# Deeper ring of one-hot rows between VectorE and TensorE in the GNN edge counting, with the buffers moved

A Trainium2 kernel in raw Bass, reviewed for correctness before it was run.

## The reference

~~~python
import numpy as np
import jax
import jax.numpy as jnp
def _softmax(x, axis=-1):
    return jax.nn.softmax(x, axis=axis)
def _gelu(x):
    return jax.nn.gelu(x, approximate=True)
def _silu(x):
    return jax.nn.silu(x)
def _sigmoid(x):
    return jax.nn.sigmoid(x)
def _layernorm(x, axis=-1, eps=1e-05):
    m = jnp.mean(x, axis=axis, keepdims=True)
    v = jnp.var(x, axis=axis, keepdims=True)
    return (x - m) / jnp.sqrt(v + eps)
def _scatter_add(tgt, idx, src, axis=0):
    return tgt.at[idx].add(src)
def _segment_sum(src, seg, n):
    return jax.ops.segment_sum(src, seg, n)
kernel_name = 'mk_gps_d1_gnn_r8_34173e'
def setup_inputs(seed: int=0):
    np.random.seed(seed)
    _w = jnp.asarray
    def _rec_inputs():
        import jax
        import jax.numpy as jnp
        _gk = jax.random.key(seed)
        x = -8.776e-05 + 1 * jax.random.normal(jax.random.fold_in(_gk, 1), (1250, 512), jnp.float32)
        src = jax.random.randint(jax.random.fold_in(_gk, 2), (20000,), 0, 1250, jnp.int32)
        dst = jnp.minimum((1250 * jax.random.uniform(jax.random.fold_in(_gk, 3), (20000,)) ** 2.0).astype(jnp.int32), 9999)
        _o = jnp.argsort(dst, stable=True)
        src = src[_o]
        dst = dst[_o]
        return (x, src, dst)
    x, src, dst = _rec_inputs()
    def _L0_gnn_setup():
        import jax, jax.numpy as jnp
        import numpy as np
        N_NODES = 1250
        N_EDGES = 20000
        D_IN = 512
        D_OUT = 512
        LEAKY_SLOPE = 0.01
        EPS = 1e-12
        key = jax.random.key(seed)
        k1, k2, k3, k4, k5, k6 = jax.random.split(key, 6)
        x = jax.random.normal(k1, (N_NODES, D_IN), dtype=jnp.float32)
        src = jax.random.randint(k2, (N_EDGES,), 0, N_NODES, dtype=jnp.int64)
        dst = jax.random.randint(k3, (N_EDGES,), 0, N_NODES, dtype=jnp.int64)
        scale = 1.0 / np.sqrt(D_IN)
        W_self = jax.random.normal(k4, (D_IN, D_OUT), dtype=jnp.float32) * scale
        W_neigh = jax.random.normal(k5, (D_IN, D_OUT), dtype=jnp.float32) * scale
        b = jax.random.normal(k6, (D_OUT,), dtype=jnp.float32) * scale
        return {'x': x, 'src': src, 'dst': dst, 'W_self': W_self, 'W_neigh': W_neigh, 'b': b}
    _L0_gnn_all = _L0_gnn_setup()
    _L0_gnn_in = {k: v for k, v in _L0_gnn_all.items() if k in ('W_self', 'W_neigh', 'b')}
    del _L0_gnn_all
    def _L0_mix_setup():
        import jax, jax.numpy as jnp
        import numpy as np
        B, N, C = (8, 1024, 512)
        H = 8
        D = C // H
        EPS = 1e-06
        def _linear_attention(q, k, v):
            qf = jax.nn.elu(q) + 1.0
            kf = jax.nn.elu(k) + 1.0
            kv = jnp.einsum('bhnd,bhne->bhde', kf, v)
            z = jnp.einsum('bhnd,bhd->bhn', qf, kf.sum(axis=2))
            out = jnp.einsum('bhnd,bhde->bhne', qf, kv) / (z[..., None] + EPS)
            return out
        key = jax.random.key(seed)
        k1, k2, k3, k4 = jax.random.split(key, 4)
        x = jax.random.normal(k1, (B, N, C), dtype=jnp.float32)
        w_qkv = jax.random.normal(k2, (C, 3 * C), dtype=jnp.float32) * (1.0 / np.sqrt(C))
        w_proj = jax.random.normal(k3, (C, C), dtype=jnp.float32) * (1.0 / np.sqrt(C))
        b_proj = jax.random.normal(k4, (C,), dtype=jnp.float32) * 0.01
        return {'x': x, 'w_qkv': w_qkv, 'w_proj': w_proj, 'b_proj': b_proj}
    _L0_mix_all = _L0_mix_setup()
    _L0_mix_in = {k: v for k, v in _L0_mix_all.items() if k in ('w_qkv', 'w_proj', 'b_proj')}
    del _L0_mix_all
    def _L0_ffn_setup():
        import jax, jax.numpy as jnp
        import numpy as np
        DIM = 512
        FFN_DIM = 1408
        GROUP = 128
        EPS = 1e-05
        def _quantize_weight(w, group_size):
            o, i = w.shape
            wg = w.reshape(o, i // group_size, group_size)
            scale = jnp.mean(jnp.abs(wg), axis=-1, keepdims=True) + EPS
            wq = jnp.clip(jnp.round(wg / scale), -1.0, 1.0) * scale
            return wq.reshape(o, i)
        def _bitlinear(x, w, group_size=GROUP):
            wq = w + jax.lax.stop_gradient(_quantize_weight(w, group_size) - w)
            return jnp.einsum('bsd,fd->bsf', x, wq)
        key = jax.random.key(seed)
        k_x, k_g, k_u, k_d = jax.random.split(key, 4)
        x = jax.random.normal(k_x, (8, 512, DIM), dtype=jnp.float32)
        sd_in = 1.0 / np.sqrt(DIM)
        sd_ffn = 1.0 / np.sqrt(FFN_DIM)
        w_gate = jax.random.normal(k_g, (FFN_DIM, DIM), dtype=jnp.float32) * sd_in
        w_up = jax.random.normal(k_u, (FFN_DIM, DIM), dtype=jnp.float32) * sd_in
        w_down = jax.random.normal(k_d, (DIM, FFN_DIM), dtype=jnp.float32) * sd_ffn
        return {'x': x, 'w_gate': w_gate, 'w_up': w_up, 'w_down': w_down}
    _L0_ffn_all = _L0_ffn_setup()
    _L0_ffn_in = {k: v for k, v in _L0_ffn_all.items() if k in ('w_gate', 'w_up', 'w_down')}
    del _L0_ffn_all
    return {'x': x, 'src': src, 'dst': dst, 'L0_gnn_W_self': _L0_gnn_in['W_self'], 'L0_gnn_W_neigh': _L0_gnn_in['W_neigh'], 'L0_gnn_b': _L0_gnn_in['b'], 'L0_mix_w_qkv': _L0_mix_in['w_qkv'], 'L0_mix_w_proj': _L0_mix_in['w_proj'], 'L0_mix_b_proj': _L0_mix_in['b_proj'], 'L0_ffn_w_gate': _L0_ffn_in['w_gate'], 'L0_ffn_w_up': _L0_ffn_in['w_up'], 'L0_ffn_w_down': _L0_ffn_in['w_down']}
def reference(x, src, dst, L0_gnn_W_self, L0_gnn_W_neigh, L0_gnn_b, L0_mix_w_qkv, L0_mix_w_proj, L0_mix_b_proj, L0_ffn_w_gate, L0_ffn_w_up, L0_ffn_w_down):
    import jax
    import jax.numpy as jnp
    def _L0_gnn_ref(x, src, dst, W_self, W_neigh, b):
        import jax, jax.numpy as jnp
        import numpy as np
        N_NODES = 1250
        N_EDGES = 20000
        D_IN = 512
        D_OUT = 512
        LEAKY_SLOPE = 0.01
        EPS = 1e-12
        msg_sum = jax.ops.segment_sum(x[src], dst, num_segments=N_NODES)
        deg = jax.ops.segment_sum(jnp.ones((src.shape[0],), x.dtype), dst, num_segments=N_NODES)
        neigh = msg_sum / jnp.maximum(deg, 1.0)[:, None]
        h = x @ W_self + neigh @ W_neigh + b
        h = jnp.where(h >= 0, h, LEAKY_SLOPE * h)
        norm = jnp.sqrt(jnp.sum(h * h, axis=1, keepdims=True))
        return h / jnp.maximum(norm, EPS)
    def _L0_mix_ref(x, w_qkv, w_proj, b_proj):
        import jax, jax.numpy as jnp
        import numpy as np
        B, N, C = (8, 1024, 512)
        H = 8
        D = C // H
        EPS = 1e-06
        def _linear_attention(q, k, v):
            qf = jax.nn.elu(q) + 1.0
            kf = jax.nn.elu(k) + 1.0
            kv = jnp.einsum('bhnd,bhne->bhde', kf, v)
            z = jnp.einsum('bhnd,bhd->bhn', qf, kf.sum(axis=2))
            out = jnp.einsum('bhnd,bhde->bhne', qf, kv) / (z[..., None] + EPS)
            return out
        b, n, c = x.shape
        qkv = x @ w_qkv
        qkv = qkv.reshape(b, n, 3, H, D).transpose(2, 0, 3, 1, 4)
        q, k, v = (qkv[0], qkv[1], qkv[2])
        attn = _linear_attention(q, k, v)
        y = attn.transpose(0, 2, 1, 3).reshape(b, n, c)
        return y @ w_proj + b_proj
    def _L0_ffn_ref(x, w_gate, w_up, w_down):
        import jax, jax.numpy as jnp
        import numpy as np
        DIM = 512
        FFN_DIM = 1408
        GROUP = 128
        EPS = 1e-05
        def _quantize_weight(w, group_size):
            o, i = w.shape
            wg = w.reshape(o, i // group_size, group_size)
            scale = jnp.mean(jnp.abs(wg), axis=-1, keepdims=True) + EPS
            wq = jnp.clip(jnp.round(wg / scale), -1.0, 1.0) * scale
            return wq.reshape(o, i)
        def _bitlinear(x, w, group_size=GROUP):
            wq = w + jax.lax.stop_gradient(_quantize_weight(w, group_size) - w)
            return jnp.einsum('bsd,fd->bsf', x, wq)
        gate = _bitlinear(x, w_gate)
        up = _bitlinear(x, w_up)
        h = jax.nn.silu(gate) * up
        return _bitlinear(h, w_down)
    xn = _layernorm(x, axis=-1)
    x = x + _L0_gnn_ref(xn, src, dst, L0_gnn_W_self, L0_gnn_W_neigh, L0_gnn_b) + _L0_mix_ref(xn[None], L0_mix_w_qkv, L0_mix_w_proj, L0_mix_b_proj)[0]
    x = x + _L0_ffn_ref(_layernorm(x, axis=-1)[None], L0_ffn_w_gate, L0_ffn_w_up, L0_ffn_w_down)[0]
    return x
_drawn_inputs = setup_inputs
def setup_inputs(seed=0):
    import zlib
    import numpy as np
    out = dict(_drawn_inputs(seed))
    spreads = {}
    factors = {'L0_gnn_W_neigh': 4.58, 'L0_gnn_b': 8.0, 'L0_mix_b_proj': 5.95}
    for name, (base, spread) in spreads.items():
        noise = np.random.default_rng([zlib.crc32(name.encode()), seed]).standard_normal(out[name].shape)
        drawn = base * np.exp(spread * noise) if base else spread * noise
        out[name] = jnp.asarray(drawn.astype(out[name].dtype))
    for name, factor in factors.items():
        out[name] = (out[name] * factor).astype(out[name].dtype)
    return out
~~~

## The kernel before

This version passed the check below.

Parts that the change does not touch are left out, as marked.

~~~python
from contextlib import ExitStack
import concourse.bass as bass
from concourse import mybir
F32 = mybir.dt.float32
F32R = mybir.dt.float32r
F16 = mybir.dt.float16
I32 = mybir.dt.int32
ALU = mybir.AluOpType
ACT = mybir.ActivationFunctionType
AX_X = mybir.AxisListType.X
P = 128
N = 1250
D = 512
KC = D // P
NT = (N + P - 1) // P
ROWS = [min(P, N - i * P) for i in range(NT)]
CHUNKS = [(0, 512), (512, 1024), (1024, N)]
CH = len(CHUNKS)
TILES_PER_CHUNK = 512 // P
HEAD = 64
EDGES = 20000
UNIT = 250
UK = UNIT // 2
UNITS = EDGES // UNIT
SRC_W = NT * P
FFN = 1408
FT = FFN // P
UNITS_W = 3 * FT
LN_EPS = 1e-5
Q_EPS = 1e-5
Z_EPS = 1e-6
NORM_EPS = 1e-12
SLOPE = 0.01
BIG = 999.0
PASSES = [(0, 0), (0, 1), (1, 0)]
def gnn_mix_ffn_kernel(nc, x, src, dst, W_self, W_neigh, b, w_qkv, w_proj, b_proj, w_gate, w_up, w_down, out):
    ctx = ExitStack()
    with ctx:
        arena = 16512
        def at(name, shape, dt, offset):
            return nc.alloc_sbuf_tensor_at(name, shape, dt, offset=arena + offset)
        def sem(name):
            return ctx.enter_context(nc.semaphore(name))
        x_sb = at("x_sb", [P, NT, D], F32, 0)
        XT = 20480
        xnT = [at("xnT_h", [P, KC, N], F32R, XT), at("xnT_l", [P, KC, N], F32R, XT + 20000)]
        wdT = [[None] * FT, [None] * FT]
        WB = 60544
        raw_w = at("raw_w", [P, 2, KC, D], F32, WB)
        WS = WB + 16384
        w_hl = [[at(f"w_{'hl'[q]}{s}", [P, KC, D], F32R, WS + 16384 * s + 8192 * q) for q in (0, 1)] for s in range(3)]
        R1 = WS + 3 * 16384
        yT = [at("yT_h", [P, KC, N], F32R, R1), at("yT_l", [P, KC, N], F32R, R1 + 20000)]
        pn = [at("pn_h", [P, NT, D], F32R, R1), at("pn_l", [P, NT, D], F32R, R1 + 20480)]
        R2 = R1 + 40960
        qfT = at("qfT", [P, KC, N], F32, R2)
        self_sb = at("self_sb", [P, NT, D], F32, R2)
        iota = at("iota", [P, SRC_W], F16, WS)
        zero16 = at("zero16", [P, 512], F16, WS + 2560)
        src_hot = at("src_hot", [P, 2, SRC_W], F16, WS + 3584)
        dst_hot = at("dst_hot", [P, 2, P], F16, WS + 8704)
        cnt_sb = at("cnt_sb", [P, SRC_W], F32, WS + 9216)
        cnt = [at("cnt_h", [P, NT, P], F32R, WS + 16384), at("cnt_l", [P, NT, P], F32R, WS + 21504)]
        hT = [at("hT_h", [P, FT, N], F32R, WB), at("hT_l", [P, FT, N], F32R, WB + 55008)]
        WT = WB + 2 * 55008
        C0 = R2 + 20480
        guT = [[at(f"guT_{'hl'[q]}{s}", [P, KC, P], F32R, WT + 4096 * s + 2048 * q) for q in (0, 1)] for s in range(4)]
        first_at = [[WB + 10240, WB + 12288], [WB + 14336, C0 + 6144]]
        guT0 = [[at(f"guT0_{'hl'[q]}{s}", [P, KC, P], F32R, first_at[s][q]) for q in (0, 1)] for s in (0, 1)]
        for j in range(FT):
            base = XT + 4096 * j if j < 9 else WT + 4096 * (j - 9)
            for q in (0, 1):
                wdT[q][j] = at(f"wdT_{'hl'[q]}{j}", [P, D], F32R, base + 2048 * q)
        ex = at("ex", [P, 2, D], F32, C0)
        vx = at("vx", [P, 2, KC, P + 2], F32, C0 + 4096)
        kvb = at("kvb", [P, KC, P + 2], F32, C0 + 4096)
        xn = at("xn", [P, 2, D], F32, C0 + 8256)
        kf = at("kf", [P, 2, D], F32, C0 + 12352)
        C1 = C0 + 16448
        b_bc = at("b_bc", [P, D], F32, C1)
        bp_bc = at("bp_bc", [P, D], F32, C1 + 2048)
        raw_f = at("raw_f", [P, 3, KC, P], F32, C0)
        q_f = at("q_f", [P, 2, KC, P], F32, C1)
        edge = at("edge", [P, 2, 2, UNITS], F32, C1 + 4096)
        ident = at("ident", [P, P], F32, C1 + 5376)
        small = C1 + 5888
        stats = at("stats", [P, 2, 6], F32, small)
        mv = at("mv", [P, NT, 2], F32, small + 64)
        rstd = at("rstd", [P, NT], F32, small + 160)
        mv2 = at("mv2", [P, 2, 2], F32, small + 224)
        col = at("col", [P, 16], F32, small + 256)
        scal = at("scal", [P, 2, 3, KC], F32, small + 320)
        rdeg = at("rdeg", [P, NT], F32, small + 416)
        eps_c = at("eps_c", [P, 1], F32, small + 480)
        rz = at("rz", [P, 2, KC, 2], F32, small + 640)
        act_f = [at(f"act_f{n}", [P, 512], F32, offset)
                 for n, offset in enumerate((C0 + 12352, small + 704, C0 + 10304))]
        E0 = R1 + 20480
        edge_i = at("edge_i", [UNITS, 2, UNIT], I32, E0)
        edge_f = at("edge_f", [UNITS, 2, UNIT], F32, E0 + 2048)
        rng = at("rng", [UNITS, 2], F32, E0 + 4096)
        win = at("win", [NT, 6, UNITS], F32, E0 + 4160)
        wcol = at("wcol", [NT, 8], F32, E0 + 6144)
        prefix = at("prefix", [NT, NT + 1], F32, E0 + 6208)
        unit_m = at("unit_m", [NT, 2, UNITS], F32, E0 + 6272)
        thr = at("thr", [NT, 1], F32, E0 + 6976)
        wrow = at("wrow", [1, 2, 16], F32, E0 + 7008)
        wreg = at("wreg", [1, 2, 16], I32, small + 512)
        ps = ctx.enter_context(nc.psum_tensor("ps", [P, 8, 512], F32))
        x_in = [sem(f"x_in{g}") for g in range(4)]
        raw_in = [sem(f"raw_in{s}") for s in range(2)]
        bias_in = sem("bias_in")
        edge_in = sem("edge_in")
        consts = sem("consts")
        eps_set = sem("eps_set")
        stat_done = sem("stat_done")
        std_done = sem("std_done")
# ... lines 118 to 131 left out
        e_f32 = sem("e_f32")
        e_t, e_copied, e_bc, e_win, e_row, e_reg = (sem("e_t"), sem("e_copied"), sem("e_bc"), sem("e_win"),
                                                   sem("e_row"), sem("e_reg"))
        q_done, qf_ready = sem("q_done"), sem("qf_ready")
# ... lines 136 to 140 left out
        gnn_const = sem("gnn_const")
        hot_free = sem("hot_free")
        hot_ready = sem("hot_ready")
        a_done = sem("a_done")
        a_copied, deg_ready = sem("a_copied"), sem("deg_ready")
# ... lines 146 to 159 left out
        X_LOADS = [(0, 2), (2, 6), (6, NT - 1), (NT - 1, NT)]
        STAT_GROUPS = [(0, 2), (2, 6), (6, NT)]
        K_, V_, Q_, PROJ_, NEIGH_, SELF_ = range(6)
        W_BLOCKS = [w_qkv[:, D:2 * D], w_qkv[:, 2 * D:3 * D], w_qkv[:, 0:D], w_proj, W_neigh, W_self]
        def w_of(block, q):
            return w_hl[block % 3][q]
        T_BANK, K_BANK, V_BANK, ACC_BANK = 0, 2, 4, 6
        ATT_BANK = 4
        A_BANK, MSG_BANK, AT_BANK = 5, 2, 3
        PE_GU = 2
        def cols(i):
            return slice(i * P, i * P + ROWS[i])
        def counts_ps(width):
            return ps[:, A_BANK:A_BANK + 3, :].rearrange("p b n -> p (b n)")[:, 0:width]
        DEG = N
        AT_GROUPS = [(0, 4), (4, 8), (8, NT)]
        def head_rows(i, width):
            bank = ATT_BANK + 2 * (i % 2)
            return ps[0:ROWS[i], bank:bank + 2, :].rearrange("p b (h n) -> p (b h) n", h=2)[:, :, 0:width]
        def ffn_weight(u):
            if u < 2 * FT:
                w = (w_gate, w_up)[u % 2]
                return w[(u // 2) * P:(u // 2 + 1) * P, :].rearrange("p (k n) -> p k n", k=KC)
            j = u - 2 * FT
            return w_down.rearrange("(c p) f -> p c f", p=P)[:, :, j * P:(j + 1) * P]
        def gu_T(u, q):
            return guT0[u][q] if u < 2 else guT[u % 4][q]
        def ffn_weight_T(u, q):
            if u < 2 * FT:
                return gu_T(u, q)[:, :, :]
            return wdT[q][u - 2 * FT][:, :].rearrange("p (c n) -> p c n", c=KC)
        ATT_LAG, YT_LAG = 5, 7
        MIX_LAG = CH * KC
        def unit_of(i, offset):
            return nc.s_assert_within(i + offset, 0, UNITS - 1, skip_runtime_bounds_check_because=
                                      "a window's first unit is at least 0 and its last at most the last unit")
        DOWN_A = 6
        LEAD = 2
        block = ctx.enter_context(nc.Block())
        @block.sync
        def _(sp):
            def load_x(g):
                i0, i1 = X_LOADS[g]
                if i1 < NT:
                    sp.dma_start(x_sb[:, i0:i1, :], x[i0 * P:i1 * P, :].rearrange("(i p) n -> p i n", p=P)
                                 ).then_inc(x_in[g], 16)
                else:
                    sp.dma_start(x_sb[0:ROWS[-1], i0, :], x[i0 * P:N, :]).then_inc(x_in[g], 16)
            def load_w(blk):
                sp.dma_start(raw_w[:, blk % 2], W_BLOCKS[blk].rearrange("(k p) n -> p k n", p=P)
                             ).then_inc(raw_in[blk % 2], 16)
            load_x(0)
            load_w(K_)
            load_w(V_)
            for g in range(1, len(X_LOADS)):
                load_x(g)
            sp.dma_start(bp_bc[:, :], b_proj.partition_broadcast(P)).then_inc(bias_in, 16)
            sp.dma_start(b_bc[:, :], b.partition_broadcast(P)).then_inc(bias_in, 16)
            sp.dma_start(edge_i[:, 0, :], src.rearrange("(m e) -> m e", e=UNIT)).then_inc(edge_in, 16)
            sp.dma_start(edge_i[:, 1, :], dst.rearrange("(m e) -> m e", e=UNIT)).then_inc(edge_in, 16)
            for blk in range(2, 6):
                if blk == 2:
                    sp.wait_ge(wk_ready, 1)
                else:
                    sp.wait_ge(w_ready, blk - 2)
                load_w(blk)
            sp.wait_ge(s_done, NT)
            for u in range(UNITS_W):
                if u >= 3:
                    sp.wait_ge(q_ready, u - 2)
# ... lines 230 to 235 left out
        def _(pool):
            steps = [0]
            def step(ins):
                steps[0] += 1
                ins.then_inc(pool_step, 1)
                pool.wait_ge(pool_step, steps[0])
            step(pool.iota(ident[:, :], pattern=[[1, P]], base=0, channel_multiplier=-1,
                           allow_small_or_imprecise_dtypes=True))
            pool.tensor_scalar(ident[:, :], ident[:, :], 0.0, None, ALU.is_equal).then_inc(consts, 1)
            pool.memset(vx[:, :, :, P:P + 2], 1.0).then_inc(consts, 1)
            step(pool.iota(prefix[:, :], pattern=[[1, NT + 1]], base=0, channel_multiplier=-1,
                           allow_small_or_imprecise_dtypes=True))
            pool.tensor_scalar(prefix[:, :], prefix[:, :], 0.0, None, ALU.is_gt).then_inc(consts, 1)
            pool.iota(thr[:, :], pattern=[[0, 1]], base=0, channel_multiplier=P,
                      allow_small_or_imprecise_dtypes=True).then_inc(consts, 1)
            pool.iota(unit_m[:, 0, :], pattern=[[1, UNITS]], base=-int(BIG), channel_multiplier=0,
                      allow_small_or_imprecise_dtypes=True).then_inc(consts, 1)
            pool.iota(unit_m[:, 1, :], pattern=[[1, UNITS]], base=1, channel_multiplier=0,
                      allow_small_or_imprecise_dtypes=True).then_inc(consts, 1)
            def w_low(blk):
                pool.wait_ge(wh_ready, blk + 1)
# ... lines 257 to 270 left out
            pool.wait_ge(w_used, 4)
            pool.iota(iota[:, :], pattern=[[1, SRC_W]], base=0, channel_multiplier=0,
                      allow_small_or_imprecise_dtypes=True).then_inc(gnn_const, 1)
            pool.memset(zero16[:, :], 0.0).then_inc(gnn_const, 1)
            pool.memset(src_hot[:, :, N:SRC_W], 1.0).then_inc(gnn_const, 1)
            def quant_diff(u):
                pool.wait_ge(qa_ready, u + 1)
# ... lines 278 to 293 left out
        def _(act):
# ... lines 295 to 313 left out
            def v_copy(i):
# ... lines 315 to 320 left out
                act.activation(vx[0:r, i % 2, :, 0:P],
                               ps[0:r, V_BANK + i % 2, :].rearrange("p (h n) -> p h n", h=KC),
                               ACT.Copy).then_inc(v_ready, 1)
            act.wait_ge(eps_set, 1)
# ... lines 325 to 352 left out
            for i in range(NT):
                r = ROWS[i]
                act.wait_ge(p_done, i + 1)
                act.activation(pn[0][0:r, i, :], ps[0:r, V_BANK + i % 2, :], ACT.Copy).then_inc(ph_ready, 1)
            def counts_copy(d):
                act.wait_ge(a_done, d + 1)
# ... lines 359 to 415 left out
        def _(dve):
# ... lines 417 to 442 left out
            def k_feature(i):
                r = ROWS[i]
                dve.wait_ge(ek_ready, i + 1)
                step(dve.tensor_scalar(ex[0:r, i % 2], ex[0:r, i % 2], 1.0, None, ALU.min))
                if i >= 2:
                    dve.wait_ge(acc_done, i - 1)
# ... lines 449 to 456 left out
            one_over_std(0)
            layer_norm(0)
            layer_norm(1)
            dve.wait_ge(wh_ready, 1)
            dve.tensor_tensor(w_of(K_, 1)[:, :, :], raw_w[:, 0], w_of(K_, 0)[:, :, :].bitcast(F32),
                              ALU.subtract).then_inc(wk_ready, 1)
            low_T(0, th_ready, xnT, xnT_ready)
            low_T(1, th_ready, xnT, xnT_ready)
            stats_of(1)
            one_over_std(1)
            layer_norm(2)
            layer_norm(3)
            stats_of(2)
            one_over_std(2)
            for s in range(2, NT + 2):
                if s < NT:
                    low_T(s, th_ready, xnT, xnT_ready)
                if s + 2 < NT:
                    layer_norm(s + 2)
                k_feature(s - 2)
            dve.wait_ge(edge_in, 32)
            step(dve.tensor_copy(edge_f[:, :, :], edge_i[:, :, :]))
            dve.tensor_reduce(rng[:, 0:1], edge_f[:, 1, :], AX_X, ALU.min)
            dve.tensor_reduce(rng[:, 1:2], edge_f[:, 1, :], AX_X, ALU.max).then_inc(e_f32, 1)
            dve.wait_ge(acc_done, NT)
            dve.wait_ge(kv_zero, 1)
            acc = ps[:, ACC_BANK:ACC_BANK + 2, :].rearrange("p b (h n) -> p (b h) n", h=2)
            for h in range(2):
                part = slice(HEAD * h, HEAD * h + HEAD)
                dve.tensor_copy(kvb[part, :, part], acc[part, :, part])
                dve.tensor_copy(kvb[part, :, P + h:P + h + 1], acc[part, :, P:P + 1]).then_inc(kvb_ready, 1)
            dve.wait_ge(e_t, 1)
            dve.tensor_copy(edge[0:UK, :, :, :].rearrange("p a k m -> p (a k m)"),
                            ps[0:UK, V_BANK, 0:4 * UNITS]).then_inc(e_copied, 1)
            dve.wait_ge(e_bc, 1)
            dve.wait_ge(consts, 6)
            lowest, highest = ps[0:NT, V_BANK + 1, 0:UNITS], ps[0:NT, V_BANK + 1, UNITS:2 * UNITS]
            step(dve.tensor_scalar(wcol[:, 0:1], thr[:, :], float(P), None, ALU.add))
            step(dve.tensor_scalar(win[:, 0, :], highest, thr[:, 0:1], None, ALU.is_ge))
            step(dve.scalar_tensor_tensor(out=win[:, 1, :], in0=lowest, scalar=wcol[:, 0:1], in1=win[:, 0, :],
                                          op0=ALU.is_lt, op1=ALU.mult))
            step(dve.tensor_tensor(win[:, 2, :], win[:, 1, :], unit_m[:, 0, :], ALU.mult))
            step(dve.tensor_tensor(win[:, 3, :], win[:, 1, :], unit_m[:, 1, :], ALU.mult))
            step(dve.tensor_reduce(wcol[:, 1:2], win[:, 2, :], AX_X, ALU.min))
            step(dve.tensor_reduce(wcol[:, 2:3], win[:, 3, :], AX_X, ALU.max))
            step(dve.tensor_scalar(wcol[:, 3:4], wcol[:, 1:2], BIG, float(UNITS - 1), ALU.add, ALU.min))
            step(dve.tensor_tensor(wcol[:, 4:5], wcol[:, 2:3], wcol[:, 3:4], ALU.subtract))
            dve.tensor_scalar(wcol[:, 5:6], wcol[:, 4:5], 1.0, None, ALU.max).then_inc(e_win, 1)
            def windows_out():
                dve.wait_ge(e_row, 1)
                step(dve.tensor_copy(wrow[0:1, :, :], ps[0:1, V_BANK, 0:32].rearrange("p (a n) -> p a n", a=2)))
                dve.tensor_copy(wreg[0:1, 0, 0:NT + 1], wrow[0:1, 0, 0:NT + 1])
                dve.tensor_tensor(wreg[0:1, 1, 0:NT], wrow[0:1, 1, 0:NT], wrow[0:1, 0, 0:NT],
                                  ALU.subtract).then_inc(e_reg, 1)
            windows_out()
            def q_feature(g):
                c0, c1 = CHUNKS[g // KC]
                w = c1 - c0
                dve.wait_ge(ek_ready, NT + g + 1)
                step(dve.tensor_scalar(ex[:, g % 2, 0:w], ex[:, g % 2, 0:w], 1.0, None, ALU.min))
                dve.scalar_tensor_tensor(out=qfT[:, g % KC, c0:c1], in0=ps[:, K_BANK + g % 2, 0:w], scalar=0.0,
                                         in1=ex[:, g % 2, 0:w], op0=ALU.max, op1=ALU.add).then_inc(qf_ready, 1)
            def divide(i):
                r = ROWS[i]
                dve.wait_ge(att_done, i + 1)
                step(dve.tensor_scalar(rz[0:r, i % 2], head_rows(i, P + 2)[:, :, P:P + 2], Z_EPS, None, ALU.add))
                step(dve.reciprocal(rz[0:r, i % 2], rz[0:r, i % 2]))
                if i >= 2:
# ... lines 525 to 527 left out
                                  rz[0:r, i % 2].unsqueeze(3).to_broadcast([r, KC, 2, HEAD]),
                                  ALU.mult).then_inc(y_ready, 1)
            def add_mix(i):
                r = ROWS[i]
                if i == 0:
                    dve.wait_ge(xb_ready, NT)
                dve.wait_ge(mix_done, i + 1)
                dve.tensor_tensor(x_sb[0:r, i, :], ps[0:r, K_BANK + i % 2, :], x_sb[0:r, i, :],
                                  ALU.add).then_inc(mix_added, 1)
            for s in range(NT + MIX_LAG):
                if s < CH * KC:
                    q_feature(s)
                if ATT_LAG <= s < NT + ATT_LAG:
                    divide(s - ATT_LAG)
                if YT_LAG <= s < NT + YT_LAG:
                    low_T(s - YT_LAG, yh_ready, yT, yl_ready)
                if s >= MIX_LAG:
                    add_mix(s - MIX_LAG)
            for i in range(NT):
                r = ROWS[i]
                dve.wait_ge(ph_ready, i + 1)
                dve.tensor_tensor(pn[1][0:r, i, :], ps[0:r, V_BANK + i % 2, :], pn[0][0:r, i, :].bitcast(F32),
                                  ALU.subtract).then_inc(p_ready, 1)
                dve.wait_ge(s_done, i + 1)
                dve.tensor_tensor(self_sb[0:r, i, :], ps[0:r, T_BANK + i % 2, :], b_bc[0:r, :],
                                  ALU.add).then_inc(s_ready, 1)
            dve.wait_ge(gnn_const, 3)
            def hot_rows(d):
                first = dve.value_load(wreg[0:1, 0, d:d + 1], min_val=0, max_val=UNITS * NT)
                last = dve.value_load(wreg[0:1, 0, d + 1:d + 2], min_val=1, max_val=UNITS * NT)
                offset = dve.value_load(wreg[0:1, 1, d:d + 1], min_val=-UNITS * NT, max_val=UNITS)
                with dve.Fori(first, last) as i:
                    m = unit_of(i, offset)
                    for k in range(2):
                        dve.wait_ge(hot_free, i * 2 + (k + 1))
                        dve.tensor_scalar(dst_hot[0:UK, k, :], iota[0:UK, d * P:(d + 1) * P],
                                          edge[0:UK, 1, k, bass.ds(m, 1)], None, ALU.is_equal)
                        dve.tensor_scalar(src_hot[0:UK, k, 0:N], iota[0:UK, 0:N], edge[0:UK, 0, k, bass.ds(m, 1)],
                                          None, ALU.is_equal).then_inc(hot_ready, 1)
            def degree(d):
                dve.wait_ge(a_copied, d + 1)
                step(dve.tensor_scalar(col[:, 6:7], cnt_sb[:, DEG:DEG + 1], 1.0, None, ALU.max))
                dve.reciprocal(rdeg[:, d:d + 1], col[:, 6:7]).then_inc(deg_ready, 1)
            def counts_low(d):
                for n, (b0, b1) in enumerate(AT_GROUPS):
                    dve.wait_ge(ah_ready, 3 * d + n + 1)
                    dve.tensor_tensor(cnt[1][:, b0:b1, :], ps[:, AT_BANK + (3 * d + n) % 2, 0:(b1 - b0) * P].rearrange(
                        "p (k n) -> p k n", k=b1 - b0), cnt[0][:, b0:b1, :].bitcast(F32),
                        ALU.subtract).then_inc(a_ready, 1)
            def node_update(d):
                r = ROWS[d]
                s = d % 2
                dve.wait_ge(msg_done, d + 1)
                dve.wait_ge(deg_ready, d + 1)
                step(dve.scalar_tensor_tensor(out=kf[0:r, s], in0=ps[0:r, MSG_BANK, :], scalar=rdeg[0:r, d:d + 1],
                                              in1=self_sb[0:r, d, :], op0=ALU.mult, op1=ALU.add))
                dve.scalar_tensor_tensor(out=kf[0:r, s], in0=kf[0:r, s], scalar=SLOPE, in1=kf[0:r, s],
                                         op0=ALU.mult, op1=ALU.max).then_inc(h_ready, 1)
                dve.wait_ge(h_ready, d + 1)
                dve.wait_ge(ss_ready, d + 1)
                step(dve.tensor_scalar(col[0:r, 8:9], col[0:r, 2 + s:3 + s], NORM_EPS, None, ALU.max))
                step(dve.reciprocal(col[0:r, 9:10], col[0:r, 8:9]))
                step(dve.scalar_tensor_tensor(out=x_sb[0:r, d, :], in0=kf[0:r, s], scalar=col[0:r, 9:10],
                                              in1=x_sb[0:r, d, :], op0=ALU.mult, op1=ALU.add))
                step(dve.bn_stats(stats[0:r, s, :], x_sb[0:r, d, :]))
                dve.bn_aggr(mv2[0:r, s, :], stats[0:r, s, :]).then_inc(st2_ready, 1)
                dve.wait_ge(st2_ready, d + 1)
                dve.wait_ge(sd2_ready, d + 1)
                step(dve.reciprocal(col[0:r, 10:11], col[0:r, 4 + s:5 + s]))
                if d >= 2:
                    dve.wait_ge(t2_done, d - 1)
                dve.tensor_scalar(xn[0:r, s], x_sb[0:r, d, :], mv2[0:r, s, 0:1], col[0:r, 10:11],
                                  ALU.subtract, ALU.mult).then_inc(xn2_ready, 1)
            def quantize(u):
                s = u % 3
                m = u % 2
                dve.wait_ge(f_in[s], 16 * (u // 3 + 1))
                step(dve.tensor_reduce(scal[:, m, 0, :], raw_f[:, s], AX_X, ALU.add, apply_absolute_value=True))
                step(dve.tensor_scalar(scal[:, m, 0, :], scal[:, m, 0, :], 1.0 / P, Q_EPS, ALU.mult, ALU.add))
                dve.tensor_scalar(scal[:, m, 1, :], scal[:, m, 0, :], 0.5, None, ALU.mult)
                step(dve.tensor_scalar(scal[:, m, 2, :], scal[:, m, 0, :], -0.5, None, ALU.mult))
                if u >= 2:
                    dve.wait_ge(ft_done, u - 1)
# ... lines 611 to 663 left out
        def _(pe):
            def transposes(i, source, bank):
                r = ROWS[i]
                for k in range(KC):
                    last = pe.transpose(ps[:, bank, k * P:k * P + r], source[0:r, k * P:(k + 1) * P], ident[0:r, 0:r])
                return last
            def product(out_, pairs):
                n = 0
                for lhs, rhs in pairs:
                    for ql, qr in PASSES:
                        last = pe.matmul(out_, lhs(ql), rhs(qr), start=(n == 0), stop=(n == 3 * len(pairs) - 1))
                        n += 1
                return last
            def node_rows(i, blk, bank, left=xnT):
                return product(ps[0:ROWS[i], bank, :],
                               [(lambda q, k=k: left[q][:, k, cols(i)], lambda q, k=k: w_of(blk, q)[:, k, :])
                                for k in range(KC)])
            def kv_accumulate(i):
# ... lines 682 to 684 left out
                for pr in range(KC):
                    last = pe.matmul(ps[:, ACC_BANK + pr // 2, 256 * (pr % 2):256 * (pr % 2) + P + 2],
                                     kf[0:r, i % 2, pr * P:(pr + 1) * P], vx[0:r, i % 2, pr, :],
                                     start=(i == 0 and pr % 2 == 0), stop=(i == NT - 1 and pr % 2 == 1), skip_group_check=True)
                last.then_inc(acc_done, 1)
            pe.wait_ge(consts, 1)
            for s in range(NT + 3):
                if s < NT:
                    pe.wait_ge(xn_ready, s + 1)
                    if s >= 2:
                        pe.wait_ge(xnT_ready, s - 1)
                    transposes(s, xn[:, s % 2, :], T_BANK + s % 2).then_inc(t_done, 1)
                if 2 <= s < NT + 2:
                    i = s - 2
                    pe.wait_ge(xnT_ready, i + 1)
                    if i == 0:
                        pe.wait_ge(wk_ready, 1)
                    if i >= 2:
                        pe.wait_ge(kf_ready, i - 1)
                    node_rows(i, K_, K_BANK + i % 2).then_inc(k_done, 1)
                    if i == 0:
                        pe.wait_ge(w_ready, V_)
                    if i >= 2:
                        pe.wait_ge(v_ready, i - 1)
                    last = node_rows(i, V_, V_BANK + i % 2)
                    last.then_inc(v_done, 1)
                if s >= 3:
                    kv_accumulate(s - 3)
            pe.wait_ge(v_done, NT)
            pe.sem_inc(w_used, 2)
            pe.wait_ge(v_ready, NT)
            pe.wait_ge(e_f32, 1)
            for a in range(2):
                for k in range(2):
                    at_ = (2 * a + k) * UNITS
                    last = pe.transpose(ps[0:UK, V_BANK, at_:at_ + UNITS], edge_f[:, a, k * UK:(k + 1) * UK],
                                        ident[0:UNITS, 0:UNITS])
            last.then_inc(e_t, 1)
            for k in range(2):
                last = pe.matmul(ps[0:NT, V_BANK + 1, k * UNITS:(k + 1) * UNITS],
                                 rng[:, k:k + 1].to_broadcast([UNITS, NT]), ident[0:UNITS, 0:UNITS],
                                 start=(k == 0), stop=(k == 1), skip_group_check=True)
            last.then_inc(e_bc, 1)
            def window_rows():
                pe.wait_ge(e_win, 1)
                pe.wait_ge(e_copied, 1)
                pe.matmul(ps[0:1, V_BANK, 0:NT + 1], wcol[:, 5:6], prefix[:, :], start=True, stop=False,
                          skip_group_check=True)
                pe.matmul(ps[0:1, V_BANK, 16:16 + NT], wcol[:, 3:4], ident[0:NT, 0:NT], start=False, stop=True,
                          skip_group_check=True).then_inc(e_row, 1)
            def q_rows(g):
                c0, c1 = CHUNKS[g // KC]
                c = g % KC
                if g >= 2:
                    pe.wait_ge(qf_ready, g - 1)
                product(ps[:, K_BANK + g % 2, 0:c1 - c0],
                        [(lambda q, k=k: w_of(Q_, q)[:, k, c * P:(c + 1) * P], lambda q, k=k: xnT[q][:, k, c0:c1])
                         for k in range(KC)]).then_inc(q_done, 1)
            def attend(i):
                pe.wait_ge(qf_ready, KC * (i // TILES_PER_CHUNK + 1))
                if i == 0:
                    pe.wait_ge(kvb_ready, 2)
                    pe.wait_ge(e_reg, 1)
                if i >= 2:
                    pe.wait_ge(y_ready, i - 1)
                for c in range(KC):
                    last = pe.matmul(head_rows(i, P + 2)[:, c, :], qfT[:, c, cols(i)], kvb[:, c, :],
                                     start=(c % 2 == 0), stop=(c % 2 == 1), skip_group_check=True)
                last.then_inc(att_done, 1)
            pe.wait_ge(w_ready, Q_)
            for s in range(NT + MIX_LAG):
# ... lines 756 to 761 left out
                if YT_LAG <= s < NT + YT_LAG:
                    i = s - YT_LAG
                    pe.wait_ge(y_ready, i + 1)
                    if i >= 2:
                        pe.wait_ge(yl_ready, i - 1)
                    transposes(i, xn[:, i % 2, :], T_BANK + i % 2).then_inc(yt_done, 1)
                if s == CH * KC:
                    pe.wait_ge(q_done, CH * KC)
                    pe.sem_inc(w_used, 1)
                    pe.wait_ge(w_ready, PROJ_)
                    pe.wait_ge(qf_ready, CH * KC)
                if s >= MIX_LAG:
                    i = s - MIX_LAG
                    pe.wait_ge(yl_ready, i + 1)
                    if i >= 2:
                        pe.wait_ge(mix_added, i - 1)
                    node_rows(i, PROJ_, K_BANK + i % 2, yT).then_inc(mix_done, 1)
            pe.wait_ge(mix_done, NT)
            pe.sem_inc(w_used, 1)
            pe.wait_ge(w_ready, SELF_)
            pe.wait_ge(yl_ready, NT)
            for i in range(NT):
                if i >= 2:
                    pe.wait_ge(p_ready, i - 1)
                    pe.wait_ge(s_ready, i - 1)
                node_rows(i, NEIGH_, V_BANK + i % 2).then_inc(p_done, 1)
                node_rows(i, SELF_, T_BANK + i % 2).then_inc(s_done, 1)
            pe.wait_ge(s_done, NT)
            pe.sem_inc(w_used, 2)
            def count_edges(d):
                if d == 0:
                    pe.wait_ge(gnn_const, 3)
                    pe.wait_ge(p_ready, NT)
                    pe.sem_inc(hot_free, 2)
                else:
                    pe.wait_ge(a_copied, d)
                for bank in range(3):
                    pe.matmul(ps[:, A_BANK + bank, :], zero16[:, 0:P], zero16[:, :], start=True, stop=False,
                              skip_group_check=True)
                first = pe.value_load(wreg[0:1, 0, d:d + 1], min_val=0, max_val=UNITS * NT)
                last_ = pe.value_load(wreg[0:1, 0, d + 1:d + 2], min_val=1, max_val=UNITS * NT)
                with pe.Fori(first, last_) as i:
                    for k in range(2):
                        pe.wait_ge(hot_ready, i * 2 + (k + 1))
                        for n0 in (0, 512, 1024):
                            n1 = min(n0 + 512, N + 2)
                            hot = pe.matmul(ps[:, A_BANK + n0 // 512, 0:n1 - n0], dst_hot[0:UK, k, :],
                                            src_hot[0:UK, k, n0:n1], start=False, stop=False, skip_group_check=True)
                        hot.then_inc(hot_free, 1)
                for bank in range(3):
                    last = pe.matmul(ps[:, A_BANK + bank, 0:2], zero16[:, 0:P], zero16[:, 0:2], start=False, stop=True,
                                     skip_group_check=True)
                last.then_inc(a_done, 1)
            def counts_T(d):
                for n, (b0, b1) in enumerate(AT_GROUPS):
                    if n == 0:
                        pe.wait_ge(a_copied, d + 1)
                    if 3 * d + n < 2:
                        pe.wait_ge(mix_added, NT)
                    else:
                        pe.wait_ge(a_ready, 3 * d + n - 1)
                    for s in range(b0, b1):
                        last = pe.transpose(ps[0:ROWS[s], AT_BANK + (3 * d + n) % 2, (s - b0) * P:(s - b0 + 1) * P],
                                            cnt_sb[:, s * P:s * P + ROWS[s]], ident[:, :])
                    last.then_inc(at_done, 1)
            def messages(d):
                pe.wait_ge(a_ready, 3 * d + 3)
                if d == 0:
                    pe.wait_ge(mix_added, NT)
                else:
                    pe.wait_ge(ss_ready, d)
                product(ps[0:ROWS[d], MSG_BANK, :],
                        [(lambda q, s=s: cnt[q][0:ROWS[s], s, 0:ROWS[d]], lambda q, s=s: pn[q][0:ROWS[s], s, :])
                         for s in range(NT)]).then_inc(msg_done, 1)
            def normed_T(d, bank_read, count):
                pe.wait_ge(xn2_ready, d + 1)
                pe.wait_ge(bank_read, count)
                transposes(d, xn[:, d % 2, :], T_BANK + d % 2).then_inc(t2_done, 1)
            for s in range(NT + 1):
                if s < NT:
                    count_edges(s)
# ... lines 843 to 887 left out
            pe.wait_ge(gu_done, 2 * CH * FT)
            pe.sem_inc(ffn1_done, 1)
            def down(i, j):
                for n, (ql, qr) in enumerate(PASSES):
# ... lines 892 to 906 left out
_INS = ['x', 'src', 'dst', 'L0_gnn_W_self', 'L0_gnn_W_neigh', 'L0_gnn_b', 'L0_mix_w_qkv', 'L0_mix_w_proj',
        'L0_mix_b_proj', 'L0_ffn_w_gate', 'L0_ffn_w_up', 'L0_ffn_w_down']
def kernel(**inputs):
# ... lines 910 to 912 left out
    from concourse.bass_utils import run_bass_kernel_spmd as _run
    nc = _bacc.Bacc("TRN2", target_bir_lowering=False, num_devices=1)
    arrays, args = {}, []
    for name in _INS:
        a = _np.ascontiguousarray(inputs[name])
        arrays[f"in_{name}"] = a
        args.append(nc.dram_tensor(f"in_{name}", a.shape, _mybir.dt.from_np(a.dtype), kind="ExternalInput").ap())
    args.append(nc.dram_tensor("out_0", (N, D), _mybir.dt.float32, kind="ExternalOutput").ap())
    gnn_mix_ffn_kernel(nc, *args)
    r = _run(nc, [arrays], core_ids=[0])
    return r.results[0]["out_0"]
~~~

## The change

The edge counts are built from one-hot rows that VectorE writes and TensorE multiplies. The change replaces the two-slot hand-off with a ring of four units of two columns each, so VectorE can run up to eight columns ahead of the matmuls. The slot is taken from the low bits of the running step count on both engines, and the initial credit on `hot_free` grows to match. `src_hot` grows to eight rows and moves behind the count buffers in the retired weight area, while `dst_hot` takes its old place.

~~~diff
--- before.py
+++ after.py
@@ -18,10 +18,12 @@
 CH = len(CHUNKS)
 TILES_PER_CHUNK = 512 // P
 HEAD = 64
 EDGES = 20000
-UNIT = 250
-UK = UNIT // 2
+COLS = 2
+UK = 125
+UNIT = COLS * UK
+RING = 4
 UNITS = EDGES // UNIT
 SRC_W = NT * P
 FFN = 1408
 FT = FFN // P
@@ -56,12 +58,12 @@
         qfT = at("qfT", [P, KC, N], F32, R2)
         self_sb = at("self_sb", [P, NT, D], F32, R2)
         iota = at("iota", [P, SRC_W], F16, WS)
         zero16 = at("zero16", [P, 512], F16, WS + 2560)
-        src_hot = at("src_hot", [P, 2, SRC_W], F16, WS + 3584)
-        dst_hot = at("dst_hot", [P, 2, P], F16, WS + 8704)
+        dst_hot = at("dst_hot", [P, RING * COLS, P], F16, WS + 3584)
         cnt_sb = at("cnt_sb", [P, SRC_W], F32, WS + 9216)
         cnt = [at("cnt_h", [P, NT, P], F32R, WS + 16384), at("cnt_l", [P, NT, P], F32R, WS + 21504)]
+        src_hot = at("src_hot", [P, RING * COLS, SRC_W], F16, WS + 26624)
         hT = [at("hT_h", [P, FT, N], F32R, WB), at("hT_l", [P, FT, N], F32R, WB + 55008)]
         WT = WB + 2 * 55008
         C0 = R2 + 20480
         guT = [[at(f"guT_{'hl'[q]}{s}", [P, KC, P], F32R, WT + 4096 * s + 2048 * q) for q in (0, 1)] for s in range(4)]
@@ -80,9 +82,9 @@
         b_bc = at("b_bc", [P, D], F32, C1)
         bp_bc = at("bp_bc", [P, D], F32, C1 + 2048)
         raw_f = at("raw_f", [P, 3, KC, P], F32, C0)
         q_f = at("q_f", [P, 2, KC, P], F32, C1)
-        edge = at("edge", [P, 2, 2, UNITS], F32, C1 + 4096)
+        edge = at("edge", [P, 2, COLS, UNITS], F32, C1 + 4096)
         ident = at("ident", [P, P], F32, C1 + 5376)
         small = C1 + 5888
         stats = at("stats", [P, 2, 6], F32, small)
         mv = at("mv", [P, NT, 2], F32, small + 64)
@@ -192,8 +194,11 @@
         MIX_LAG = CH * KC
         def unit_of(i, offset):
             return nc.s_assert_within(i + offset, 0, UNITS - 1, skip_runtime_bounds_check_because=
                                       "a window's first unit is at least 0 and its last at most the last unit")
+        def ring_slot(i):
+            return nc.s_assert_within((i & (RING - 1)) * COLS, 0, (RING - 1) * COLS, skip_runtime_bounds_check_because=
+                                      "the lowest bits of a step count number the ring's units")
         DOWN_A = 6
         LEAD = 2
         block = ctx.enter_context(nc.Block())
         @block.sync
@@ -486,9 +491,9 @@
                 dve.tensor_copy(kvb[part, :, part], acc[part, :, part])
                 dve.tensor_copy(kvb[part, :, P + h:P + h + 1], acc[part, :, P:P + 1]).then_inc(kvb_ready, 1)
             dve.wait_ge(e_t, 1)
             dve.tensor_copy(edge[0:UK, :, :, :].rearrange("p a k m -> p (a k m)"),
-                            ps[0:UK, V_BANK, 0:4 * UNITS]).then_inc(e_copied, 1)
+                            ps[0:UK, V_BANK, 0:2 * COLS * UNITS]).then_inc(e_copied, 1)
             dve.wait_ge(e_bc, 1)
             dve.wait_ge(consts, 6)
             lowest, highest = ps[0:NT, V_BANK + 1, 0:UNITS], ps[0:NT, V_BANK + 1, UNITS:2 * UNITS]
             step(dve.tensor_scalar(wcol[:, 0:1], thr[:, :], float(P), None, ALU.add))
@@ -557,14 +562,15 @@
                 last = dve.value_load(wreg[0:1, 0, d + 1:d + 2], min_val=1, max_val=UNITS * NT)
                 offset = dve.value_load(wreg[0:1, 1, d:d + 1], min_val=-UNITS * NT, max_val=UNITS)
                 with dve.Fori(first, last) as i:
                     m = unit_of(i, offset)
-                    for k in range(2):
-                        dve.wait_ge(hot_free, i * 2 + (k + 1))
-                        dve.tensor_scalar(dst_hot[0:UK, k, :], iota[0:UK, d * P:(d + 1) * P],
+                    slot = ring_slot(i)
+                    for k in range(COLS):
+                        dve.wait_ge(hot_free, i * COLS + (k + 1))
+                        dve.tensor_scalar(dst_hot[0:UK, bass.ds(slot + k, 1), :], iota[0:UK, d * P:(d + 1) * P],
                                           edge[0:UK, 1, k, bass.ds(m, 1)], None, ALU.is_equal)
-                        dve.tensor_scalar(src_hot[0:UK, k, 0:N], iota[0:UK, 0:N], edge[0:UK, 0, k, bass.ds(m, 1)],
-                                          None, ALU.is_equal).then_inc(hot_ready, 1)
+                        dve.tensor_scalar(src_hot[0:UK, bass.ds(slot + k, 1), 0:N], iota[0:UK, 0:N],
+                                          edge[0:UK, 0, k, bass.ds(m, 1)], None, ALU.is_equal).then_inc(hot_ready, 1)
             def degree(d):
                 dve.wait_ge(a_copied, d + 1)
                 step(dve.tensor_scalar(col[:, 6:7], cnt_sb[:, DEG:DEG + 1], 1.0, None, ALU.max))
                 dve.reciprocal(rdeg[:, d:d + 1], col[:, 6:7]).then_inc(deg_ready, 1)
@@ -714,10 +720,10 @@
             pe.sem_inc(w_used, 2)
             pe.wait_ge(v_ready, NT)
             pe.wait_ge(e_f32, 1)
             for a in range(2):
-                for k in range(2):
-                    at_ = (2 * a + k) * UNITS
+                for k in range(COLS):
+                    at_ = (COLS * a + k) * UNITS
                     last = pe.transpose(ps[0:UK, V_BANK, at_:at_ + UNITS], edge_f[:, a, k * UK:(k + 1) * UK],
                                         ident[0:UNITS, 0:UNITS])
             last.then_inc(e_t, 1)
             for k in range(2):
@@ -791,23 +797,26 @@
             def count_edges(d):
                 if d == 0:
                     pe.wait_ge(gnn_const, 3)
                     pe.wait_ge(p_ready, NT)
-                    pe.sem_inc(hot_free, 2)
+                    pe.sem_inc(hot_free, RING * COLS)
                 else:
                     pe.wait_ge(a_copied, d)
                 for bank in range(3):
                     pe.matmul(ps[:, A_BANK + bank, :], zero16[:, 0:P], zero16[:, :], start=True, stop=False,
                               skip_group_check=True)
                 first = pe.value_load(wreg[0:1, 0, d:d + 1], min_val=0, max_val=UNITS * NT)
                 last_ = pe.value_load(wreg[0:1, 0, d + 1:d + 2], min_val=1, max_val=UNITS * NT)
                 with pe.Fori(first, last_) as i:
-                    for k in range(2):
-                        pe.wait_ge(hot_ready, i * 2 + (k + 1))
+                    slot = ring_slot(i)
+                    for k in range(COLS):
+                        pe.wait_ge(hot_ready, i * COLS + (k + 1))
                         for n0 in (0, 512, 1024):
                             n1 = min(n0 + 512, N + 2)
-                            hot = pe.matmul(ps[:, A_BANK + n0 // 512, 0:n1 - n0], dst_hot[0:UK, k, :],
-                                            src_hot[0:UK, k, n0:n1], start=False, stop=False, skip_group_check=True)
+                            hot = pe.matmul(ps[:, A_BANK + n0 // 512, 0:n1 - n0],
+                                            dst_hot[0:UK, bass.ds(slot + k, 1), :],
+                                            src_hot[0:UK, bass.ds(slot + k, 1), n0:n1],
+                                            start=False, stop=False, skip_group_check=True)
                         hot.then_inc(hot_free, 1)
                 for bank in range(3):
                     last = pe.matmul(ps[:, A_BANK + bank, 0:2], zero16[:, 0:P], zero16[:, 0:2], start=False, stop=True,
                                      skip_group_check=True)
~~~

## The check

The check is the build for the chip, then a run in the instruction-level simulator with its race detector on. The run must end, and the outputs must be finite and agree with the reference within bounds. The ways it can end:

A. it passes
B. a data race: two accesses to the same memory (SBUF, PSUM or DRAM) that nothing orders, a PSUM bank conflict among them
C. a semaphore race: a wait that different increments can meet, or an increment or clear that is not ordered with a wait and can change what the wait sees
D. deadlock or hang: instructions wait on each other for ever, whether the build finds the cycle, the simulator stops, or the run times out
E. NaN or inf turns up in an output or on the way
F. wrong values: finite, but they differ from the reference by more than the check allows
G. a read of memory that was never written or still holds another tile's data, or an access out of bounds
H. the build refuses the kernel: no space, an operand or instruction that the hardware rules do not allow, or a check of the builder such as low-precision accumulation
I. the chip stops the program with an error

## The review, before the run

**Layout.** `src_hot` takes 8 × 1280 × 2 = 20480 bytes, from WS+26624 to WS+47104, below R1 = WS+49152. `dst_hot` takes 2048 bytes and ends at WS+5632, below `cnt_sb` at WS+9216. `cnt` ends at WS+26624. The GNN scratch buffers do not overlap one another.

**Overlap with the weights, the least trusted place.** `w_hl[s]` sits at `WS + 16384 * s + 8192 * q`, and `w_of` uses `block % 3`.
- PROJ (3) is in slot 0, WS to WS+16384.
- NEIGH (4) is in slot 1, with its low half at WS+24576..32768.
- SELF (5) is in slot 2, with its high half at WS+32768..40960 and its low half up to WS+49152.

The old `src_hot` lay at WS+3584..8704, inside PROJ's slot. The new one lies over the low half of NEIGH and nearly all of SELF.

Its first writer is GpSimd: `pool.memset(src_hot[:, :, N:SRC_W], 1.0).then_inc(gnn_const, 1)`. That follows `pool.wait_ge(w_used, 4)`, which no hunk changes. The `w_used` count goes +2 after V, +1 after Q, +1 after `pe.wait_ge(mix_done, NT)`, and +2 after `pe.wait_ge(s_done, NT)`. A value of 4 therefore frees PROJ only; NEIGH and SELF are released at 6.

After raising `w_used` to 4, TensorE waits on `w_ready` and `yl_ready`. It then runs ten tiles of `node_rows(i, NEIGH_, ...)` and `node_rows(i, SELF_, ...)`, which read those slots. TensorE waits for `gnn_const` only later, in `count_edges(0)`. Nothing orders the memset with these reads.

Row j of the memset touches WS+26624+2560j+2500, for 60 bytes.
- Row 0 is WS+29124..29184, which is NEIGH low, k=2, columns 113–127.
- Row 1 falls in NEIGH low, k=3.
- Row 2 is WS+34244, which is SELF high, k=0, columns 369–383.
- Rows 3 and 4 are in SELF high, and rows 5–7 in SELF low.

All eight rows hit live weights. A pair of fp16 ones reads back as about 0.0078 in fp32, so values would be damaged too, but the unordered write and read come first.

**VectorE's writes to `src_hot`.** They follow a loop with `dve.wait_ge(s_done, i + 1)` for every tile, and then `dve.wait_ge(gnn_const, 3)`. These are safe against the weights.

**Ring arithmetic.** TensorE grants 8 credits. VectorE's column n waits for `hot_free` ≥ n+1, so n−7 columns have been consumed, and column n−8, the former owner of the slot, is done. `hot_ready` is waited at n+1 on TensorE. The step count runs on across tiles through the prefix in `wreg`, so both engines compute the same slot. No deadlock is seen.

**Uninitialised reads.** The matmul reads columns to N+2. VectorE writes 0..N and the memset covers N..SRC_W of all eight rows.

**PSUM.** The transposes still fill 2·2·80 = 320 columns, and `2 * COLS * UNITS` agrees. Banks and accumulation flags are unchanged.

**Later reuse.** `hT` covers this area. It already covered `cnt` and `pn`, which the last `messages` reads after the last count, so the ordering that protects those also covers `src_hot`.

**Build.** `bass.ds(slot + k, 1)` keeps a unit dimension, so `tensor_scalar` gets [125,1,128] out against [125,128] in, and matmul operands gain a middle dimension. The visible code never shows a case like it, nor `&` on a loop value. A refusal is possible but less likely than the race.

**Numerics.** Zeros and ones in fp16 are exact, and the order of accumulation is unchanged.

Chances: A 4%, B 76%, C 1%, D 1%, E 1%, F 5%, G 1%, H 10%, I 1%.
Forecast: B

## The result

The version failed with a data race.

~~~text
RaceCondition: Single-core race (core 0)
WRITE(src_hot_71) without proper synchronization with prior op READ(w_h2_57) which is Pool instruction #29, but this WRITE is only synchronized with Pool instructions through #27.
Prior Instruction I-291 :  PL TensorTensor wait:S[wh_ready]>=6 out=[dt.float32r@w_l2_58_set:[[2048, 128], [1, 2048]]] in=[dt.float32@raw_w_52_set+2048:[[4096, 128], [1, 2048]], dt.float32@w_h2_57_set:[[2048, 128], [1, 2048]]] op=AluOpType.subtract  update:S[w_ready]++1
Current Instruction I-295 :  PL Memset out=[dt.float16@src_hot_71_set+1250:[[10240, 128], [1280, 8], [1, 30]]] mode=Const constant=15360  update:S[gnn_const]++1
~~~

## The repair

A later version passed the same check. Against the failing version:

~~~diff
--- before.py
+++ after.py
@@ -51,24 +51,24 @@
         raw_w = at("raw_w", [P, 2, KC, D], F32, WB)
         WS = WB + 16384
         w_hl = [[at(f"w_{'hl'[q]}{s}", [P, KC, D], F32R, WS + 16384 * s + 8192 * q) for q in (0, 1)] for s in range(3)]
         R1 = WS + 3 * 16384
         yT = [at("yT_h", [P, KC, N], F32R, R1), at("yT_l", [P, KC, N], F32R, R1 + 20000)]
         pn = [at("pn_h", [P, NT, D], F32R, R1), at("pn_l", [P, NT, D], F32R, R1 + 20480)]
         R2 = R1 + 40960
         qfT = at("qfT", [P, KC, N], F32, R2)
         self_sb = at("self_sb", [P, NT, D], F32, R2)
-        iota = at("iota", [P, SRC_W], F16, WS)
-        zero16 = at("zero16", [P, 512], F16, WS + 2560)
-        dst_hot = at("dst_hot", [P, RING * COLS, P], F16, WS + 3584)
-        cnt_sb = at("cnt_sb", [P, SRC_W], F32, WS + 9216)
+        src_hot = at("src_hot", [P, RING * COLS, SRC_W], F16, WB)
+        iota = at("iota", [P, SRC_W], F16, WS + 4096)
+        zero16 = at("zero16", [P, 512], F16, WS + 6656)
+        dst_hot = at("dst_hot", [P, RING * COLS, P], F16, WS + 7680)
+        cnt_sb = at("cnt_sb", [P, SRC_W], F32, WS + 9728)
         cnt = [at("cnt_h", [P, NT, P], F32R, WS + 16384), at("cnt_l", [P, NT, P], F32R, WS + 21504)]
-        src_hot = at("src_hot", [P, RING * COLS, SRC_W], F16, WS + 26624)
         hT = [at("hT_h", [P, FT, N], F32R, WB), at("hT_l", [P, FT, N], F32R, WB + 55008)]
         WT = WB + 2 * 55008
         C0 = R2 + 20480
         guT = [[at(f"guT_{'hl'[q]}{s}", [P, KC, P], F32R, WT + 4096 * s + 2048 * q) for q in (0, 1)] for s in range(4)]
         first_at = [[WB + 10240, WB + 12288], [WB + 14336, C0 + 6144]]
         guT0 = [[at(f"guT0_{'hl'[q]}{s}", [P, KC, P], F32R, first_at[s][q]) for q in (0, 1)] for s in (0, 1)]
         for j in range(FT):
             base = XT + 4096 * j if j < 9 else WT + 4096 * (j - 9)
             for q in (0, 1):
@@ -271,18 +271,19 @@
             pool.wait_ge(acc_done, NT)
             pool.memset(kvb[:, :, :], 0.0).then_inc(kv_zero, 1)
             w_low(PROJ_)
             w_low(NEIGH_)
             w_low(SELF_)
             pool.wait_ge(w_used, 4)
             pool.iota(iota[:, :], pattern=[[1, SRC_W]], base=0, channel_multiplier=0,
                       allow_small_or_imprecise_dtypes=True).then_inc(gnn_const, 1)
             pool.memset(zero16[:, :], 0.0).then_inc(gnn_const, 1)
+            pool.wait_ge(w_ready, SELF_)
             pool.memset(src_hot[:, :, N:SRC_W], 1.0).then_inc(gnn_const, 1)
             def quant_diff(u):
                 pool.wait_ge(qa_ready, u + 1)
                 if u >= 2:
                     pool.wait_ge(ft_done, u - 1)
                 pool.tensor_tensor(q_f[:, u % 2], q_f[:, u % 2], raw_f[:, u % 3], ALU.subtract).then_inc(q_ready, 1)
             for u in range(LEAD):
                 quant_diff(u)
             for j in range(FT):
~~~

## Which parts matter

Each of these was run through the same check:

- only the part of the repair at lines 60 to 65 (from `iota = at("iota", [P, SRC_W], F16, WS)`) of the failing version: failed with a data race ("RaceCondition: Single-core race (core 0) / WRITE(src_hot_65) without proper synchronization with prior op READ(raw_w_52) which is Pool instruction #28, but this WRITE is only synchronized with Pool instructions through #27. / Prior Instruction I-289 :  PL TensorTensor wait:S[wh_ready]>=5 out=[dt.float32r@w_l1_56_set:[[2048, 128], [1, 2048]]] in=[dt.float32@raw_w_52_set:[[4096, 128], [1, 2048]], dt.float32@w_h1_55_set:[[2048, 128], [1, 2048]]] op=AluOpType.subtract  update:S[w_ready]++1")
- only the part of the repair at lines 280 to 280 (from `pool.memset(src_hot[:, :, N:SRC_W], 1.0).then_inc(gnn_const, 1)`) of the failing version: failed with a data race ("RaceCondition: Single-core race (core 0) / READ(w_l1_56) without proper synchronization with prior op WRITE(src_hot_71) which is Pool instruction #32, but this READ is only synchronized with Pool instructions through #29. / Prior Instruction I-296 :  PL Memset wait:S[w_ready]>=5 out=[dt.float16@src_hot_71_set+1250:[[10240, 128], [1280, 8], [1, 30]]] mode=Const constant=15360  update:S[gnn_const]++1")

## Why

**The fault.** The move to `src_hot = at("src_hot", [P, RING * COLS, SRC_W], F16, WS + 26624)` puts the buffer over weights that are still live. Slot 1 (`w_l1` at WS+24576..32768) holds NEIGH's low half. Slot 2 (`w_h2` at WS+32768..40960, then its low half) holds SELF. The old place, WS+3584..8704, lay inside PROJ's slot 0.

The first writer is `pool.memset(src_hot[:, :, N:SRC_W], 1.0).then_inc(gnn_const, 1)`. The only wait between the weight preparation and it was `pool.wait_ge(w_used, 4)`. TensorE raises that semaphore to 4 after `pe.wait_ge(w_ready, PROJ_)` and `pe.wait_ge(mix_done, NT)`, so a value of 4 frees PROJ's slot only.

**How the message arises.** `w_ready` reaches 3 with PROJ's subtract, 4 with NEIGH's and 5 with SELF's. The prior instruction waits for `wh_ready` ≥ 6 and writes `w_l2`, so it is `w_low(SELF_)`, Pool #29. The partial run names NEIGH's subtract, `wh_ready` ≥ 5, as #28. PROJ's is therefore #27, and the `w_used` wait carries `w_ready` ≥ 3, which is "only synchronized with Pool instructions through #27".

The memset pattern starts at element 1250 and has eight rows, 1280 elements apart. Rows 2, 3 and 4 begin at WS+34244, WS+36804 and WS+39364, inside `w_h2`, which #29 reads. Both instructions run on GpSimd, and the detector does not take that engine's program order as an order between them.

**A second race behind the first.** TensorE still has to run ten tiles of `node_rows(i, NEIGH_, ...)` and `node_rows(i, SELF_, ...)` after raising `w_used` to 4. The run with only the added wait exposes this. The memset is then #32, and a read of `w_l1` is ordered only through #29, which is what `pe.wait_ge(w_ready, SELF_)` gives. The reading instruction is not printed. In the code shown, TensorE's NEIGH products are the readers of `w_l1` at that point.

**The repair.** Both parts are needed, as the runs show.

- The layout lines put `src_hot` at WB..WB+20480. That covers `raw_w` (WB..WS) and the first 4096 bytes of PROJ's slot. The weights TensorE still reads are no longer touched. `iota`, `zero16`, `dst_hot` and `cnt_sb` shift up because `src_hot` now takes WS..WS+4096. They end at WS+14848, still inside PROJ's slot.
- `pool.wait_ge(w_ready, SELF_)` orders the memset behind the subtracts that read `raw_w`. With the layout lines alone, the memset raced with #28's read of `raw_w`.

This cures the fault: the memory the memset now writes is dead. Among the lines shown, the new wait stands on the completion of the last readers of `raw_w`, and the unchanged `pool.wait_ge(w_used, 4)` still stands on TensorE's reads of PROJ's slot, where rows 6 and 7 fall. The wait cannot block for ever, since earlier Pool instructions make the increments.

The ring itself is unrelated. `ring_slot`, the credit of `RING * COLS`, and the `bass.ds` operands are untouched by the repair and passed with it.

**Not settled.** Each failing run prints one report and no outputs, so nothing shows whether wrong values would have followed. The repaired `src_hot` also shares WB+10240..16384 with `guT0`. The lines that order that reuse are left out, and only the passing run vouches for it. Keeping the faulty layout and waiting for `w_used` ≥ 6 before the memset would also seem to order it after TensorE's reads, at the cost of delaying it (not run).

## On a chip

Harm is likely on a chip: GpSimd can write pairs of fp16 ones into NEIGH and SELF weights while TensorE still multiplies with them, and the Trainium skill's "Trainium Architecture — The Big Picture" calls unsynchronised access by engines to one memory a real hazard. For the printed GpSimd pair alone no harm is shown: both instructions cover the same partitions, and "GPSIMD Engine Reference" describes the hazard for partitions that a different core wrote.

## The review in hindsight

The review was right. The step that decided it was to set the byte ranges of the new `src_hot` beside the `w_hl` slots and then ask what the unchanged `w_used` wait releases: "A value of 4 therefore frees PROJ only; NEIGH and SELF are released at 6." Its row addresses match the memset pattern in the tool's message.

It named the TensorE reads as the partner of the race. The detector reported another reader first, GpSimd's own subtract for SELF, which the review did not consider. The calls to `w_low` just before the memset were among the lines left out, so this was hard to see. The TensorE race is borne out as well: the run with only the added wait reports an unordered read of `w_l1`, the NEIGH half the review worked out for rows 0 and 1.

The 10% left for a build refusal over `bass.ds(slot + k, 1)` and `&` proved unneeded, since the repaired version keeps both and passes.

## What to carry to other kernels

When a buffer at a hand-set address moves or grows, list every tensor whose bytes the new range covers, and for each find the last reader and the last writer, on every engine, and the wait that puts the first write behind them. An unchanged wait may have been sufficient only for the old address: work out which release each semaphore value stands for. Look at small set-up writes such as a memset of a padding strip as well as the main writer, and do not count program order on GpSimd as an order the race detector accepts.
